# A change to a kernel

A Trainium2 kernel in raw Bass. Each change is traced through the code before it is run; then its result is given, and at the end why.

## The inputs

From the reference program:

~~~python
kernel_name = 'mk_gnn_resnorm_d4_gnn_r32_a93b61'
~~~

The reference program's inputs, by name, type and shape:

~~~text
x: float32 [3125, 256]
src: int32 [50000]
dst: int32 [50000]
edge_attr_50: float32 [50000, 50]
edge_type_2: int32 [50000]
edge_weight: float32 [50000]
L1_gnn_query: float32 [64, 256]
L1_gnn_gate_w1: float32 [512, 256]
L1_gnn_gate_b1: float32 [256]
L1_gnn_gate_w2: float32 [256, 256]
L1_gnn_gate_b2: float32 [256]
L1_gnn_W1: float32 [2, 768, 512]
L1_gnn_q1: float32 [512, 4]
L1_gnn_k1: float32 [512, 4]
L1_gnn_b1: float32 [512]
L1_gnn_W2: float32 [2, 512, 512]
L1_gnn_q2: float32 [512, 4]
L1_gnn_k2: float32 [512, 4]
L1_gnn_b2: float32 [512]
L1_gnn_W3: float32 [2, 512, 128]
L1_gnn_q3: float32 [128, 1]
L1_gnn_k3: float32 [128, 1]
L1_gnn_b3: float32 [128]
L1_gnn_proj_w: float32 [128, 256]
L1_gnn_proj_b: float32 [256]
L2_gnn_aw_W: float32 [256, 256]
L2_gnn_aw_b: float32 [256]
L2_gnn_m1_W: float32 [50, 256]
L2_gnn_m1_b: float32 [256]
L2_gnn_m2_W: float32 [256, 256]
L2_gnn_m2_b: float32 [256]
L2_gnn_o1_W: float32 [256, 256]
L2_gnn_o1_b: float32 [256]
L2_gnn_o2_W: float32 [256, 256]
L2_gnn_o2_b: float32 [256]
L3_gnn_W: float32 [256, 256]
L3_gnn_b: float32 [256]
~~~

## The kernel

This version passes the check below. Parts that the changes do not touch are left out, as marked.

~~~python
from contextlib import ExitStack
import numpy as np
import concourse.bass as bass
from concourse import mybir
F32 = mybir.dt.float32
I32 = mybir.dt.int32
ALU = mybir.AluOpType
ACT = mybir.ActivationFunctionType
AX = mybir.AxisListType
N, E, D = 3125, 50000, 256
P = 125
NT, ET = N // P, E // P
# ... lines 13 to 15 left out
R = 2 * K
KH = R // 2
# ... lines 18 to 28 left out
KS = -(-STEPS // U) * U
NODE_SHIFT = 0.5 / P - 0.5
T = 12
# ... lines 32 to 35 left out
ROUND = 12582912.0
PI_SAFE = 3.1415925
BIG = 1.0e30
def host_constants():
# ... lines 40 to 50 left out
    part, heads = np.arange(H4), np.zeros((H4, 8 + T), np.float32)
# ... lines 52 to 70 left out
    def sem(self, name):
        self.sems.append(self.nc.alloc_semaphore(f"{self.phase}_{name}"))
        return self.sems[-1]
EP, EF = 125, 400
SUBS = 4
WIN = 8
NF = 4
BATCH, NBATCH = 25, 5
SPLIT = 13
def layer0_list(nc, mem, dr, col, turns, wk):
# ... lines 81 to 87 left out
    carry, fresh, rank, place, chunk = (mem.sb(n, [EP, EF]) for n in ("carry", "fresh", "rank", "place", "chunk"))
# ... lines 89 to 95 left out
    NTB = BATCH * SUBS
    inchunk = mem.sb("inchunk", [T100, NTB, WIN])
    picked = [mem.sb(f"picked{q}", [T100, NTB, 64]) for q in range(2)]
    valued = [mem.sb(f"valued{q}", [T100, NTB, WIN, NF]) for q in range(2)]
# ... lines 100 to 106 left out
    psk = mem.ps("k")
    later = [score_buffers(mem, 2, wk[0], 4, psk[:, 0:256]), score_buffers(mem, 3, wk[1], 1, psk[:, 256:512])]
    weights_in, scores, scores_kept = mem.sem("weights_in"), mem.sem("scores"), mem.sem("scores_kept")
# ... lines 110 to 113 left out
    vec = nc.vector
# ... lines 115 to 120 left out
    with nc.Block() as block:
        @block.sync
        def _(sp):
            for t, name in ((raw["src"], "src"), (raw["dst"], "dst"), (th, "edge_weight")):
                sp.dma_start(t[:], dr[name].rearrange("(p f) -> p f", p=EP)).then_inc(landed, 16)
            for t, name in ((ident, "c_ident"), (tri, "c_tri"), (iota, "c_iota")):
                sp.dma_start(t[:], dr[name]).then_inc(landed, 16)
            for n, sc in zip((2, 3), later):
                score_load(nc, sp, sc, dr[f"W{n}_t"], dr[f"L1_gnn_k{n}"], dr[f"L1_gnn_q{n}"], weights_in)
            sp.wait_ge(rho_copied, 2)
            sp.dma_start(dr["rho"].rearrange("(a p) r -> p a r", p=100), rh[:]).then_inc(stored, 16)
            sp.wait_ge(stored, 16)
        @block.vector
        def _(dve):
# ... lines 135 to 240 left out
            def gather(b):
                for h in range(2):
# ... lines 243 to 250 left out
                    for r in range(n):
                        here = flat[:, bass.ds(starts[r], WIN * NF)]
# ... lines 253 to 283 left out
        def _(act):
            act.wait_ge(angles, 1)
            nc.scalar.activation(sn[:], y1[:], ACT.Sin).then_inc(sines, 1)
            nc.scalar.activation(cs[:], y2[:], ACT.Sin).then_inc(sines, 1)
            act.wait_ge(scores, 1)
            for sc in later:
                n = sc["blocks"] * 2 * 2 * sc["heads"]
                nc.scalar.copy(sc["wk"][:].rearrange("p b r s -> p (b r s)"), sc["psk"][:, 0:n]).then_inc(scores_kept, 1)
            act.wait_ge(scores_kept, 2)
            for n in range(6):
                act.wait_ge(turned, n + 1)
                nc.scalar.copy(tp[:, n, :].rearrange("e (p s) -> e s p", s=SUBS),
                               pst[n % 2][0:T100, 0:SUBS * EP].rearrange("e (s p) -> e s p", s=SUBS)).then_inc(copied, 1)
            for n in range(2):
                act.wait_ge(rho_turned, n + 1)
                nc.scalar.copy(rh[:, 4 * n:4 * n + 4, :].rearrange("p a r -> p (a r)"), pst[n][0:100, :]).then_inc(rho_copied, 1)
        @block.tensor
        def _(pe):
# ... lines 302 to 311 left out
            last.then_inc(scores, 1)
# ... lines 313 to 339 left out
def layer0_turn(nc, mem, dr, col, turns, mt):
# ... lines 341 to 365 left out
    vec = nc.vector
    W2 = G // 2 * KH
    blocks = (slice(0, KH), slice(KH, R))
    def flat(ap):
        return ap.rearrange("p n r -> p (n r)")
    with nc.Block() as block:
# ... lines 372 to 397 left out
        def _(dve):
# ... lines 399 to 428 left out
            def grow_x(k, q, lv, h):
                dve.wait_ge(sems["z_made"], k * (2 * (LV - 1)) + 2 * lv - 1 + h)
                here = xc[q][:, h].rearrange("p o n r -> p (o n r)")
                vec.tensor_tensor(here, psz[h][:, 0:2 * W2], here, ALU.add).then_inc(sems["x_grown"], 1)
# ... lines 433 to 495 left out
        def _(act):
# ... lines 497 to 500 left out
            def copy_y(k, n, q):
                rows = blocks[1] if n == LV - 1 else slice(0, R)
                for h in range(2):
                    act.wait_ge(sems["y_made"], k * (2 * LV) + 2 * n + h + 1)
                    to = xc[q][rows, h, 0] if n == 0 else ysb[rows, h]
                    nc.scalar.copy(flat(to), psy[h][rows, 0:W2]).then_inc(sems["y_copied"], 1)
            def fill(k, q):
                act.wait_ge(sems["x_grown"], k * (2 * (LV - 2)) + 2 * LV - 2)
                for b in blocks:
                    nc.scalar.copy(full[b, :, b].rearrange("p (h n) r -> p h n r", h=2), xc[q][b, :, 0]).then_inc(sems["full_made"], 1)
                for h in range(2):
                    act.wait_ge(sems["z_made"], k * (2 * (LV - 1)) + 2 * (LV - 1) - 1 + h)
                    nc.scalar.copy(full[blocks[1], 2 * h:2 * h + 2, blocks[0]],
                                   psz[h][blocks[1], 0:W2].rearrange("p (n r) -> p n r", r=KH)).then_inc(sems["full_made"], 1)
            def copy_r(k, c):
                act.wait_ge(sems["r_made"], k * G + c + 1)
                nc.scalar.copy(rs[:], psr[:, 0:D]).then_inc(sems["r_copied"], 1)
# ... lines 518 to 630 left out
    k["place"], k["value"] = mem.sb("k_place", [P, ET], I32), mem.sb("k_value", [P, ET, 2], I32)
# ... lines 632 to 637 left out
def edge_order(nc, mem, dr, keep):
# ... lines 639 to 659 left out
    cont, single, both = mem.sb("cont", [4, KS + 1]), mem.sb("single", [4, KS]), mem.sb("both", [4, 2, KS])
    heads = mem.sb("heads2", [H4, 8 + T])
# ... lines 662 to 671 left out
    vec = nc.vector
    def tiles(name):
        return dr[name].rearrange("(c p l) -> p c l", p=EC, l=P)
    with nc.Block() as block:
        @block.sync
        def _(sp):
            for n, t in list(ints.items()) + [("edge_weight", ew)]:
                sp.dma_start(t[:], tiles(n)).then_inc(landed, 16)
            sp.dma_start(ident[:], dr["c_ident"]).then_inc(landed, 16)
            sp.dma_start(tri[:], dr["c_tri"]).then_inc(landed, 16)
            sp.dma_start(iota[:], dr["c_iota"]).then_inc(landed, 16)
            sp.dma_start(column[:], dr["c_column"]).then_inc(landed, 16)
            sp.dma_start(heads[:], dr["c_heads"]).then_inc(landed, 16)
            sp.wait_ge(floats, 1)
            with nc.allow_non_contiguous_dma(reason="one word per edge tile"):
                sp.dma_start(dr["ends"].rearrange("(c p) -> p c", p=EC), f["dst"][:, :, P - 1]).then_inc(stored, 16)
            sp.wait_ge(stored, 16)
            sp.dma_start(lasts[:], dr["ends"].partition_broadcast(P)).then_inc(back, 16)
            sp.wait_ge(blank, 1)
            for name, w in (("qe", 8), ("qe1", 2)):
                sp.dma_start(dr[name][0:E, :].rearrange("(p r) s -> p (r s)", p=P), zeros[:, 0:E // P * w]).then_inc(stored, 16)
            for r in range(3):
                sp.wait_ge(masked, r + 1)
                sp.dma_start(dr["masks"][r * NR:(r + 1) * NR].rearrange("s p c -> p s c"), mrow[:]).then_inc(mask_out, 16)
            sp.wait_ge(mask_out, 48)
            sp.wait_ge(stored, 48)
        @block.gpsimd
        def _(pool):
            pool.wait_ge(found, 1)
            for t in range(NT):
                nc.gpsimd.indirect_dma_start(
                    out=near_i[:, t, :], out_offset=None, in_=dr["dst"].rearrange("(e l) -> e l", l=P),
                    in_offset=bass.IndirectOffsetOnAxis(ap=tile_i[:, t:t + 1], axis=0)).then_inc(near_in, 16)
        @block.vector
        def _(dve):
# ... lines 707 to 714 left out
            vec.tensor_scalar(node[:], iota[0:P, 0:NT], float(P), column[0:P, 0:1], ALU.mult, ALU.add)
# ... lines 716 to 723 left out
            for b in range(0, NT, NB):
# ... lines 725 to 727 left out
                vec.tensor_reduce(tile_of[:, b:b + NB], less[:], AX.X, ALU.add)
                dve.drain()
            vec.tensor_scalar(clamped[:], tile_of[:], float(ET - 1), None, ALU.min)
# ... lines 731 to 735 left out
            vec.scalar_tensor_tensor(row[:], f["edge_type_2"][:], float(N), f["src"][:], ALU.mult, ALU.add)
            vec.tensor_scalar(d1[:], fd[:], 1.0, None, ALU.add)
            vec.tensor_scalar(lo[:], fd[:, :, 0], 1.0 / P, NODE_SHIFT, ALU.mult, ALU.add)
            vec.tensor_scalar(hi[:], fd[:, :, P - 1], 1.0 / P, NODE_SHIFT, ALU.mult, ALU.add)
            dve.drain()
            vec.tensor_scalar(lo[:], lo[:], ROUND, -ROUND, ALU.add, ALU.add)
            vec.tensor_scalar(hi[:], hi[:], ROUND, -ROUND, ALU.add, ALU.add)
# ... lines 743 to 753 left out
            vec.tensor_scalar(tmp[:], tmp[:], ROUND, None, ALU.add)
            dve.drain()
            vec.tensor_scalar(tmp[:], tmp[:], -ROUND, None, ALU.add)
            vec.tensor_scalar(ew[:], ew[:], float(np.float32(np.pi / 10.0)), float(np.pi / 2), ALU.mult, ALU.add)
# ... lines 758 to 771 left out
            for c in range(NEC):
                vec.tensor_scalar(at_or_past[:, c], iota[0:EC, 0:KS], start[:, c:c + 1], None, ALU.is_ge)
                vec.tensor_scalar(gapb[:, c], one[:, c], gap[:, c:c + 1], None, ALU.mult)
                vec.tensor_scalar(eid[:, c], one[:, c], column[0:EC, 0:1], float(EC * c - 1), ALU.add, ALU.add)
# ... lines 776 to 783 left out
            for n, dst in enumerate((nk, valid, steps, None, None, keep["cut"], None)):
# ... lines 785 to 788 left out
                elif n == 1:
# ... lines 790 to 792 left out
                    vec.tensor_scalar(valid[:], valid[:], float(1 - NT), float(NT - 1), ALU.mult, ALU.add)
# ... lines 794 to 800 left out
                    vec.tensor_scalar(apart[:], apart[:], float(NT), float(NT), ALU.mult, ALU.min)
                    dve.drain()
                    vec.tensor_tensor(keep["part"][:], apart[:], ends_of[:, :, :, 0], ALU.max)
                elif n == 2:
                    vec.scalar_tensor_tensor(steps[:], nk[:], -float(P), ps, ALU.mult, ALU.add).then_inc(taken, 1)
                    dve.drain()
                    vec.tensor_scalar(keep["dloc"][:, 0:KS], steps[:], -1.0, None, ALU.add)
                    vec.tensor_scalar(spread[:], steps[:].rearrange("p (s t) -> p s t", t=T).unsqueeze(2).broadcast_to(
# ... lines 809 to 825 left out
            for sums, op in ((lower, ALU.is_lt), (equal, ALU.is_equal)):
                for b in range(0, NT, NB):
# ... lines 828 to 830 left out
                    vec.tensor_reduce(sums[:, b:b + NB], less[:, :, 0:P], AX.X, ALU.add)
                    dve.drain()
            vec.scalar_tensor_tensor(lower[:], tile_of[:], float(P), lower[:], ALU.mult, ALU.add)
            vec.tensor_scalar(equal[:], equal[:], 0.0, None, ALU.is_gt)
            vec.tensor_scalar(node[:], node[:], float(E), None, ALU.add)
# ... lines 836 to 863 left out
            for r in range(3):
# ... lines 865 to 867 left out
                for at, edge in ((P + 1, 0), (2 * P + 1, P - 1)):
                    vec.tensor_tensor(differ[:], dl, dl[:, :, edge:edge + 1].broadcast_to([H4, NR, P]), ALU.not_equal)
# ... lines 870 to 876 left out
                vec.tensor_tensor(differ[:], iota[0:H4, 0:P].unsqueeze(1).broadcast_to([H4, NR, P]),
                                  dl[:, :, 0:1].broadcast_to([H4, NR, P]), ALU.is_equal)
                dve.drain()
                vec.tensor_scalar(mrow[:, :, 3 * P + 1:MW], differ[:], heads[:, 8:9], None, ALU.mult)
# ... lines 881 to 883 left out
        def _(act):
            act.wait_ge(cosine, 1)
            nc.scalar.activation(cut[:], ew[:], ACT.Sin).then_inc(cosine, 1)
# ... lines 887 to 921 left out
def gate_weights(mem):
    return dict(pr=projection_buffers(mem, 6, 512, 4), gw1=mem.sb("gw1", [128, 4, D]), gw2=mem.sb("gw2", [128, 2, D]),
                gb1=mem.sb("gb1", [128, 2]), gb2=mem.sb("gb2", [128, 2]), gc=mem.sb("gc", [128, 2]),
                qc=mem.sb("qc", [128, 2]), qb=mem.sb("qb", [128, 2, P]), xb=mem.sb("xb", [P, 2, 512]),
                kb=mem.sb("kb", [P, 2, 8]))
def source_order(nc, mem, dr, keep, gate):
    src, tile, lane = mem.sb("src", [P, ET]), mem.sb("tile", [P, ET]), mem.sb("lane", [P, ET])
    hot, running = mem.sb("hot", [P, NT, ET]), mem.sb("running", [P, NT, ET])
    before, count, base = mem.sb("before", [P, NT]), mem.sb("count", [P, NT]), mem.sb("base", [P, NT])
    place, step = mem.sb("place", [P, ET]), mem.sb("step", [P, ET])
    need, wide, ends = mem.sb("need", [NT, 1]), mem.sb("wide", [NT, P]), mem.sb("ends", [NT, 1])
    past = mem.sb("past", [NT, KS])
    blank = mem.sb("blank", [P, KS, 2], I32)
    iota, tri, ones = mem.sb("iota", [128, 512]), mem.sb("tri", [128, 128]), mem.sb("ones", [P, P])
    ps_lanes, ps_total, ps_first, ps_end, ps_step = (mem.ps(n) for n in ("lanes", "total", "first", "end", "step"))
    landed, blanked, cleared, counted, totals, spread, started, passed, listed = (mem.sem(n) for n in (
        "landed", "blanked", "cleared", "counted", "totals", "spread", "begun", "passed", "listed"))
# ... lines 939 to 944 stand in the diff
        @block.sync
        def _(sp):
            sp.dma_start(iota[:], dr["c_iota"]).then_inc(landed, 16)
            sp.dma_start(tri[:], dr["c_tri"]).then_inc(landed, 16)
            with nc.allow_non_contiguous_dma(reason="short vectors"):
                sp.dma_start(gate["qc"][:], dr["L1_gnn_query"][0].rearrange("(b p) -> p b", p=128)).then_inc(weights_in, 16)
                sp.dma_start(gate["gb1"][:], dr["L1_gnn_gate_b1"].rearrange("(b p) -> p b", p=128)).then_inc(weights_in, 16)
                sp.dma_start(gate["gb2"][:], dr["L1_gnn_gate_b2"].rearrange("(b p) -> p b", p=128)).then_inc(weights_in, 16)
            sp.dma_start(gate["gw1"][:], dr["L1_gnn_gate_w1"].rearrange("(b p) o -> p b o", p=128)).then_inc(weights_in, 16)
            sp.dma_start(gate["gw2"][:], dr["L1_gnn_gate_w2"].rearrange("(b p) o -> p b o", p=128)).then_inc(weights_in, 16)
            projection_load(nc, sp, pr, dr["L1_gnn_W1"], dr["W1_t"], dr["L1_gnn_k1"], dr["L1_gnn_q1"], weights_in)
            sp.wait_ge(blanked, 1)
            sp.dma_start(dr["grouped"].rearrange("(p s) c -> p (s c)", p=P), blank[:].rearrange("p s c -> p (s c)")).then_inc(
                cleared, 16)
            sp.wait_ge(cleared, 16)
            sp.wait_ge(weights_in, 16 * LOADS)
        @block.tensor
        def _(pe):
# ... lines 963 to 972 left out
            for o in range(2):
                for b in range(2):
                    last = mm(pr["psk"][:, 128 + o:129 + o], gate["gw1"][:, 2 + b, 128 * o:128 * o + 128], gate["qc"][:, b:b + 1],
                              start=(b == 0), stop=(b == 1))
            last.then_inc(gate_c, 1)
            pe.wait_ge(query_rows, 1)
            for r in range(2):
                for b in range(2):
                    mm(pr["psx"][r][0:P, :], gate["qb"][:, b, :], pr["w"][:, 2 + b, r, :], start=(b == 0), stop=(b == 1))
            score_weights(nc, pr).then_inc(scores, 1)
            pe.wait_ge(scaled, 1)
            for r in range(2):
                for b in range(2):
                    last = mm(pr["psk"][0:P, 256 + 8 * r:264 + 8 * r], gate["qb"][:, b, :], pr["wk"][:, 2 + b, r, :],
                              start=(b == 0), stop=(b == 1))
            last.then_inc(bias_made, 1)
        @block.vector
        def _(dve):
# ... lines 991 to 998 left out
            vec.tensor_scalar(tile[:], src[:], 1.0 / P, NODE_SHIFT, ALU.mult, ALU.add)
            vec.tensor_copy(keep["value"][:, :, 0], keep["dst_tile"][:])
            dve.drain()
            vec.tensor_scalar(tile[:], tile[:], ROUND, -ROUND, ALU.add, ALU.add)
            dve.wait_ge(landed, 32)
            dve.drain()
            vec.tensor_tensor(hot[:], tile[:].unsqueeze(1).broadcast_to([P, NT, ET]),
                              iota[0:P, 0:NT].unsqueeze(2).broadcast_to([P, NT, ET]), ALU.is_equal)
            vec.scalar_tensor_tensor(lane[:], tile[:], -float(P), src[:], ALU.mult, ALU.add)
            dve.drain()
            flat = hot[:].rearrange("p b t -> p (b t)")
            vec.tensor_tensor_scan(running[:].rearrange("p b t -> p (b t)"), flat, flat, 0.0, ALU.add, ALU.max)
            vec.tensor_copy(keep["value"][:, :, 1], lane[:])
            dve.drain()
            vec.tensor_copy(before[:, 1:NT], running[:, 0:NT - 1, ET - 1])
            dve.drain()
            vec.tensor_tensor(count[:], running[:, :, ET - 1], before[:], ALU.subtract)
# ... lines 1016 to 1020 left out
            vec.tensor_scalar(need[:], need[:], ROUND, -ROUND, ALU.add, ALU.add)
            dve.drain()
            vec.tensor_scalar(wide[:], ones[0:NT, 0:P], need[:, 0:1], None, ALU.mult)
            dve.drain()
            dve.nop().then_inc(spread, 1)
            dve.wait_ge(started, 1)
            vec.tensor_tensor(ends[:], ps_end[0:NT, 0:1], need[:], ALU.add)
            vec.tensor_scalar(base[:], ps_first[0:P, 0:NT], float(P), -1.0, ALU.mult, ALU.add)
            dve.drain()
            vec.tensor_scalar(past[:], iota[0:NT, 0:KS], ends[:, 0:1], None, ALU.is_ge)
            vec.tensor_tensor(base[:], base[:], before[:], ALU.subtract)
            dve.drain()
            dve.nop().then_inc(passed, 1)
            dve.wait_ge(weights_in, 16 * LOADS)
            for b in range(2):
                vec.tensor_scalar(gate["qb"][:, b, :], wide_ones[:], gate["qc"][:, b:b + 1], None, ALU.mult)
            dve.drain()
# ... lines 1038 to 1072 stand in the diff
            out=dr["grouped"], out_offset=bass.IndirectOffsetOnAxis(ap=keep["place"][:, t:t + 1], axis=0),
            in_=keep["value"][:, t, :], in_offset=None).then_inc(sem, 16)
def put_queries(nc, qe, keep, t, qsb, sem):
    nc.gpsimd.indirect_dma_start(
        out=qe, out_offset=bass.IndirectOffsetOnAxis(ap=keep["q_row"][:, t:t + 1], axis=0),
        in_=qsb[:, t].rearrange("p r h -> p (r h)"), in_offset=None).then_inc(sem, 16)
def node_tiles(nc, keep, first, count):
    _, tiles = nc.values_load_multi_w_load_instructions(
        keep["nk"][0:1, bass.ds(first, count)], engines=(mybir.EngineType.DVE,), min_val=0, max_val=NT - 1,
        skip_runtime_bounds_check_because="node tiles of steps are made on chip within 0 and NT - 1")
    return tiles
def part_tiles(nc, keep, s, engine):
    parts = T // HF
    _, values = nc.values_load_multi_w_load_instructions(
        keep["part"][:].rearrange("o s p -> o (s p)")[:, bass.ds(s * parts, parts)], engines=(engine,), min_val=0, max_val=NT,
        skip_runtime_bounds_check_because="parts are made on chip as tile numbers below NT, or NT")
    return values
def attention(nc, mem, dr, keep, agg, heads, width, layer, coming):
    H, W = heads, width // heads
    F, HT, PART = H * (W + 1), heads * T, P * 2 * heads
# ... lines 1093 to 1110 left out
    hot = mem.sb("hot", [H4, 8 + T])
    ones, zero = mem.sb("ones4", [4, 1]), mem.sb("zero", [P, 1])
    sc, al = mem.sb("sc", [P, H, T]), mem.sb("al", [P, H, T])
    both, dw = mem.sb("both", [HT, 2 * P]), mem.sb("dw", [HT, P + 1])
# ... lines 1115 to 1133 left out
    vec, mm = nc.vector, nc.tensor.matmul
    PARTS = T // HF
    coming_in = nm("coming_in")
    with nc.Block() as block:
        @block.gpsimd
        def _(pool):
            for c in range(NEC):
                nc.gpsimd.indirect_dma_start(
                    out=first[:, c].rearrange("p r h -> p (r h)"), out_offset=None, in_=q_table,
                    in_offset=bass.IndirectOffsetOnAxis(ap=keep["first"][:, c:c + 1], axis=0)).then_inc(first_in, 16)
            for step in range(STEPS):
                q, j = step // T % 3, step % T
                if step >= 3 * T and step % HF == 0:
                    pool.wait_ge(summed, step - 2 * T + HF)
                nc.gpsimd.indirect_dma_start(
                    out=gx[:, q, j, :], out_offset=None, in_=table, in_offset=bass.IndirectOffsetOnAxis(
                        ap=keep["row_step"][:, step:step + 1], axis=0)).then_inc(x_in[q], 16)
        @block.sync
        def _(sp):
# ... lines 1153 to 1157 left out
            sp.dma_start(hot[:], dr["c_heads"]).then_inc(landed, 16)
# ... lines 1159 to 1194 left out
        def _(act):
# ... lines 1196 to 1198 left out
            def scale(s, q):
                act.wait_ge(weights_made, s + 1)
                for j in range(T):
                    for h in range(H - 1 if j < shared * HF else H):
                        here = gx[:, q, j, h * (W + 1):(h + 1) * (W + 1)]
                        last = nc.scalar.activation(here, here, ACT.Copy, scale=wt[q][:, h, j:j + 1])
                    last.then_inc(acted, 1)
            act.wait_ge(blank, 1)
            for h in range(H):
                act.wait_ge(q_summed, h + 1)
                nc.scalar.copy(qs[:, :, h], psw[h % 2][0:P, 0:KS]).then_inc(q_taken, 1)
            nc.scalar.activation(agg[:, 0:spread_tiles, 0:F], zero[:].unsqueeze(2).broadcast_to([P, spread_tiles, F]),
# ... lines 1211 to 1221 left out
        def _(pe):
# ... lines 1223 to 1227 left out
            def list_ends(s):
                pe.wait_ge(ends_made, s + 1)
                pe.nop().then_inc(held, 1)
                for n in range(2):
                    last = mm(psc[0:H, n * T:n * T + T], lhs[:, n, :], hot[0:HT, 8:8 + T], start=True, stop=True)
# ... lines 1233 to 1248 left out
            def sums(s, q, p, together):
                n = s * T + p * HF
                for j in range(HF):
# ... lines 1252 to 1259 left out
                    for half in range(banks):
                        at = p * HF + j
                        last = mm(psa[b][0:P, half, 0:BF], sel[:, 0, p, j, :], gx[:, q, at, half * BF:(half + 1) * BF],
# ... lines 1263 to 1305 left out
        def _(dve):
# ... lines 1307 to 1340 left out
            def spread_in_tiles(s, q, landings):
# ... lines 1342 to 1347 left out
                vec.tensor_tensor(lhs[:], hot[0:HT, 0:H].unsqueeze(1).broadcast_to([HT, 2, H]),
                                  both[:, P - 1:P + 1].unsqueeze(2).broadcast_to([HT, 2, H]), ALU.mult).then_inc(ends_made, 1)
            def spread_over_tiles(s):
                here = bass.ds(s * T, T)
                dve.wait_ge(ends_listed, s + 1)
                vec.tensor_tensor_scan(state_f[:, bass.ds(s * T + 1, T)], keep["ntile"][0:H, 0, here], psc[0:H, 0:T],
                                       state_f[:, bass.ds(s * T, 1)], ALU.add, ALU.max)
                vec.tensor_tensor_scan(state_b[:, T - 1::-1], keep["ntile"][0:H, 1, here],
# ... lines 1356 to 1360 left out
                vec.tensor_tensor(wide[:], carry[:].unsqueeze(2).broadcast_to([H, 2, H, T]),
                                  ident[0:H, 0:H].unsqueeze(1).unsqueeze(3).broadcast_to([H, 2, H, T]), ALU.mult).then_inc(
# ... lines 1363 to 1389 left out
            def last_head(s, q, p, loads=False):
                tiles = None
                if p < shared:
                    here = gx[:, q, p * HF:p * HF + HF, (H - 1) * (W + 1):F]
# ... lines 1394 to 1405 left out
            def add(n, b, tile, steps):
                dve.wait_ge(summed, n + steps + T)
                here = agg[:, bass.ds(tile, 1), 0:F].rearrange("p o (b f) -> p (o b) f", b=banks)
                vec.tensor_tensor(here, psa[b][0:P, :, 0:BF], here, ALU.add).then_inc(added, steps)
                dve.drain()
            def grow_and_add(n, tile, steps):
                dve.wait_ge(summed, n + steps + T)
                here = agg[:, bass.ds(tile, 1), 0:F].rearrange("p o f -> p (o f)")
# ... lines 1414 to 1471 left out
def rows(ap, t, base=0):
# ... lines 1473 to 1478 left out
    vec = nc.vector
# ... lines 1480 to 1489 left out
    vec = nc.vector
# ... lines 1491 to 1494 left out
def projection_buffers(mem, blocks, width, heads):
    outs = width // 128
    return dict(blocks=blocks, width=width, heads=heads, outs=outs,
                w=mem.sb("w", [128, blocks, 2, width]), wt=mem.sb("wt", [128, outs, 2, blocks * 128]),
                qk=mem.sb("qk", [128, outs, 2, heads]), wk=mem.sb("wk", [128, blocks, 2, 2 * heads]),
                psx=[mem.ps(f"x{r}") for r in range(2)], psk=mem.ps("k"))
def score_buffers(mem, n, wk, heads, psk):
    outs = {4: 4, 1: 1}[heads]
    return dict(blocks=4, heads=heads, outs=outs, wk=wk, psk=psk, wt=mem.sb(f"wt{n}", [128, outs, 2, 512]),
                qk=mem.sb(f"qk{n}", [128, outs, 2, heads]))
# ... lines 1505 to 1518 left out
def score_weights(nc, pr):
    heads, outs = pr["heads"], pr["outs"]
# ... lines 1521 to 1524 left out
                last = nc.tensor.matmul(pr["psk"][:, at:at + 2 * heads], pr["wt"][:, o, r, b * 128:b * 128 + 128],
                                        pr["qk"][:, o].rearrange("p s h -> p (s h)"), start=(o == 0),
                                        stop=(o == outs - 1))
    return last
def take_score_weights(nc, pr):
    n = pr["blocks"] * 2 * 2 * pr["heads"]
    return nc.vector.tensor_copy(pr["wk"][:].rearrange("p b r s -> p (b r s)"), pr["psk"][:, 0:n])
def table_row(pr, xsb, r):
    H, W = pr["heads"], pr["width"] // pr["heads"]
# ... lines 1534 to 1537 left out
def nodes_gate(nc, mem, dr, keep, mt, gate):
    LAST, GN, RING = len(GROUPS) - 1, 4, 3
    pr, gw1, gw2, gc, gb2, xb, kb = (gate[n] for n in ("pr", "gw1", "gw2", "gc", "gb2", "xb", "kb"))
    psx = [pr["psx"], [mem.ps(f"x{r}b") for r in range(2)]]
# ... lines 1542 to 1558 left out
    vec, mm = nc.vector, nc.tensor.matmul
# ... lines 1560 to 1565 left out
    with nc.Block() as block:
# ... lines 1567 to 1616 left out
        def _(pool):
            nc.gpsimd.memset(power[:], -0.5).then_inc(powered, 1)
            pool.wait_ge(powered, 1)
            def root(g):
                pool.wait_ge(var_made, g + 1)
                nc.gpsimd.tensor_tensor(rsd[:, tiles(g)], var[:, tiles(g)], power[:, 0:len(GROUPS[g])], ALU.pow).then_inc(
                    rsd_made, 1)
            root(0)
            root(1)
            for g in range(LAST + 1):
                for j, t in enumerate(GROUPS[g]):
                    if j == min(2, len(GROUPS[g]) - 1) and g + 2 <= LAST:
                        root(g + 2)
                    group_edges(nc, pool, dr, keep, range(6 * t, 6 * t + 6), grouped)
                    pool.wait_ge(taken, t + 1)
                    put_queries(nc, dr["qe"], keep, t, qsb, put)
            pool.wait_ge(grouped, 16 * 6 * NT)
            pool.wait_ge(put, 16 * NT)
        @block.tensor
        def _(pe):
# ... lines 1637 to 1677 left out
            def table(t):
# ... lines 1679 to 1682 left out
                blocks = [(x0t[:, g % 2, 0, at:at + P], 0), (x0t[:, g % 2, 1, at:at + P], 1), (x1t[:, g % 2, 0, at:at + P], 4),
# ... lines 1684 to 1713 left out
        def _(act):
            def take_x1(g):
# ... lines 1716 to 1719 left out
                nc.scalar.copy(x1t[:, g % 2, :, 0:n], psg[:, :, 0:n]).then_inc(x1t_made, 1)
# ... lines 1721 to 1726 left out
            def gate(g):
# ... lines 1728 to 1734 left out
            def take_x0(g):
# ... lines 1736 to 1739 left out
                nc.scalar.copy(x0[:, 0:n].rearrange("p t c -> p (t c)"), psg[0:P].rearrange("p b c -> p (b c)")[:, 0:n * D]).then_inc(
# ... lines 1741 to 1747 left out
        def _(dve):
            def residual(k):
# ... lines 1750 to 1752 left out
                here = slice(some.start, some.stop)
                vec.tensor_tensor(xn[:, here], psy[0:P, 0:len(some), :], xn[:, here], ALU.add).then_inc(y_taken, 1)
# ... lines 1755 to 1768 left out
            def gate(g):
# ... lines 1770 to 1775 left out
            def take(t):
# ... lines 1777 to 1782 left out
                scores = pr["psk"][0:P, 0:16].rearrange("p (r s) -> p r s", r=2)
# ... lines 1784 to 1813 left out
def nodes_attend(nc, mem, dr, keep, agg, bias, w, wk, width, heads, first):
    F, H = width, heads
    FW, RING, RAW, AHEAD = F + H, 3, 4, 3
    pr = dict(w=w, wk=wk, heads=H, width=F, psx=[mem.ps(f"x{r}") for r in range(2)], psk=mem.ps("k"))
    psx = [pr["psx"], [mem.ps(f"x{r}b") for r in range(2)]]
    psk, pst = [pr["psk"], mem.ps("kb")], [mem.ps(f"t{q}") for q in range(2)]
# ... lines 1820 to 1831 left out
    vec, mm = nc.vector, nc.tensor.matmul
    xw = (dr["xw"] if H == 4 else dr["xw1"]).rearrange("(r n) c -> n r c", r=2)
    SCATTERS, BEFORE = (3, 6 * NT) if first else (2, 9 * NT)
    with nc.Block() as block:
# ... lines 1836 to 1858 left out
        def _(pool):
            for t in range(NT):
                group_edges(nc, pool, dr, keep, range(BEFORE + SCATTERS * t, BEFORE + SCATTERS * (t + 1)), grouped)
                pool.wait_ge(taken, t + 1)
                put_queries(nc, dr["qe" if H == 4 else "qe1"], keep, t, qsb, put)
            pool.wait_ge(grouped, 16 * SCATTERS * NT)
            pool.wait_ge(put, 16 * NT)
# ... lines 1866 to 1901 left out
        def _(act):
# ... lines 1903 to 1908 left out
            def take_rest(t):
                if H == 4:
# ... lines 1911 to 1913 left out
                    nc.scalar.copy(table_row(pr, xsb[:, t % RING], 1)[:, :, 0:F // H], heads_of(pr, psx[t % 2][1][0:P, 0:F])).then_inc(
# ... lines 1915 to 1940 left out
        def _(dve):
            def attend(t):
                here = agg[:, t, 0:4 * 129].rearrange("p (h c) -> p h c", c=129)
# ... lines 1944 to 1959 left out
            def take(t):
# ... lines 1961 to 1967 left out
                scores = psk[t % 2][0:P, 0:4 * H].rearrange("p (r s) -> p r s", r=2)
# ... lines 1969 to 1995 left out
def nodes_mix(nc, mem, dr, keep, agg, weights):
# ... lines 1997 to 2003 left out
    xa, xb = mem.sb("xa", [P, NT, D]), mem.sb("xb", [P, NT, D])
# ... lines 2005 to 2014 left out
    vec, mm = nc.vector, nc.tensor.matmul
# ... lines 2016 to 2019 left out
    with nc.Block() as block:
        @block.sync
        def _(sp):
            for g in range(LAST + 1):
                if g:
                    sp.wait_ge(x_in, 32 * g)
                sp.dma_start(xa[:, tiles(g)], by_node("x0", g)).then_inc(x_in, 16)
                sp.dma_start(xb[:, tiles(g)], by_node("x1", g)).then_inc(x_in, 16)
            for g in range(LAST + 1):
                sp.wait_ge(x2_made, g + 1)
                sp.dma_start(by_node("x2", g), xa[:, tiles(g)]).then_inc(x2_out, 16)
                sp.wait_ge(h2_made, g + 1)
                sp.dma_start(by_node("h2", g), hsb[:, g % 2, 0:len(GROUPS[g])]).then_inc(h2_out[g % 2], 16)
            sp.wait_ge(x2_out, 16 * (LAST + 1))
            sp.wait_ge(h2_out[0], 16 * (LAST // 2 + 1))
            sp.wait_ge(h2_out[1], 16 * ((LAST + 1) // 2))
        @block.gpsimd
        def _(pool):
            nc.gpsimd.memset(power[:], -0.5).then_inc(powered, 1)
            pool.wait_ge(powered, 1)
            def root(out, x, g, made, done):
                n = len(GROUPS[g])
                pool.wait_ge(made, g + 1)
                nc.gpsimd.tensor_tensor(out[:, tiles(g)], x[:, tiles(g)], power[:, 0:n], ALU.pow).then_inc(done, 1)
            at = iter(range(11 * NT, 14 * NT))
            for n in range(6):
                group_edges(nc, pool, dr, keep, (next(at),), grouped)
            for g in range(LAST + 1):
                root(inv, ssm, g, squared, inv_made)
                for n in range(4):
                    group_edges(nc, pool, dr, keep, (next(at),), grouped)
                root(rsd, var, g, var_made, rsd_made)
                for n in range(4):
                    group_edges(nc, pool, dr, keep, (next(at),), grouped)
            group_edges(nc, pool, dr, keep, at, grouped)
            pool.wait_ge(grouped, 16 * 3 * NT)
# ... lines 2056 to 2107 left out
        def _(act):
            def take_turned(g):
                n = len(GROUPS[g]) * P
                act.wait_ge(turned, g + 1)
                if g >= 2:
                    act.wait_ge(o_made, g - 1)
                nc.scalar.activation(ht[:, g % 2, 0:n], pst[:, 0:n], ACT.Relu).then_inc(ht_made, 1)
            def take_table(g):
                n = len(GROUPS[g])
                act.wait_ge(x2_turned, g + 1)
                if g:
                    act.wait_ge(table, g)
                nc.scalar.copy(x2t[:, :, 0:n * P], psu[:, :, 0:n * P]).then_inc(x2t_made, 1)
            take_turned(0)
            take_turned(1)
            for g in range(LAST + 2):
                if g + 1 < LAST:
                    take_turned(g + 2)
                if g:
                    take_table(g - 1)
        @block.vector
        def _(dve):
# ... lines 2130 to 2145 left out
            def take_table(g):
# ... lines 2147 to 2150 left out
                vec.tensor_tensor(hsb[:, g % 2, 0:n], psh[0:P, 0:n, :], ab[:].unsqueeze(1).broadcast_to([P, n, D]), ALU.add).then_inc(
# ... lines 2152 to 2198 left out
    _, values = nc.values_load_multi_w_load_instructions(
        keep["part"][:].rearrange("o s p -> o (s p)")[:, bass.ds(first, count)], engines=(engine,), min_val=0, max_val=NT,
        skip_runtime_bounds_check_because="parts are made on chip as tile numbers below NT, or NT")
# ... lines 2202 to 2213 left out
def filter_sum(nc, mem, dr, keep, agg, coming):
# ... lines 2215 to 2221 left out
    half = mem.sb("half", [128, 1])
# ... lines 2223 to 2231 left out
    e_in, hot_in = ([mem.sem(f"{n}{q}") for q in range(2)] for n in ("e", "hot"))
    coming_in = mem.sem("coming_in")
    vec, mm = nc.vector, nc.tensor.matmul
# ... lines 2235 to 2244 left out
    with nc.Block() as block:
        @block.gpsimd
        def _(pool):
            for step in range(STEPS):
                j, n = step % HF, step // HF
                if j == 0 and n >= LAP:
                    pool.wait_ge(ms_made, n - LAP + 1)
                nc.gpsimd.indirect_dma_start(
                    out=gx[:, n % LAP, j, :], out_offset=None, in_=dr["h2"], in_offset=bass.IndirectOffsetOnAxis(
                        ap=keep["src_step"][:, step:step + 1], axis=0)).then_inc(x_in[n % LAP], 16)
# ... lines 2255 to 2336 left out
        def _(act):
            def log(parts):
# ... lines 2339 to 2344 left out
                for x, lg, made in parts[::-1]:
                    nc.scalar.activation(lg[:], lg[:], ACT.Ln, scale=0.5, bias=half[0:lg.shape[0], :]).then_inc(made, 1)
# ... lines 2347 to 2362 left out
        def _(dve):
# ... lines 2364 to 2370 left out
            def make_f2(i, r):
                if runs(i, r):
                    dve.wait_ge(filt, i * LAP + r + 1)
                    vec.tensor_tensor(f2[r % 2][:], ps2[0:P], mb[:].unsqueeze(1).broadcast_to([P, HF, D]), ALU.add).then_inc(
# ... lines 2375 to 2382 left out
            def add(i, r, tile):
                def one(to, j):
                    here = agg[:, bass.ds(to, 1), 0:D].rearrange("p o f -> p (o f)")
# ... lines 2386 to 2419 left out
def nodes_filter(nc, mem, dr, keep, agg, weights):
# ... lines 2421 to 2424 left out
    half = mem.sb("half", [128, 1])
# ... lines 2426 to 2436 left out
    vec, mm = nc.vector, nc.tensor.matmul
# ... lines 2438 to 2441 left out
    with nc.Block() as block:
        @block.sync
        def _(sp):
            for g in range(LAST + 1):
                if g:
                    sp.wait_ge(x_in, 16 * g)
                sp.dma_start(xr[:, tiles(g)], by_node("x2", g)).then_inc(x_in, 16)
            for g in range(LAST + 1):
                sp.wait_ge(x3_made, g + 1)
                sp.dma_start(by_node("x3", g), xr[:, tiles(g)]).then_inc(x3_out, 16)
                sp.wait_ge(h3_made, g + 1)
                sp.dma_start(by_node("h3", g), hs[:, g % 2, 0:len(GROUPS[g])]).then_inc(h3_out[g % 2], 16)
            sp.wait_ge(x3_out, 16 * (LAST + 1))
            sp.wait_ge(h3_out[0], 16 * (LAST // 2 + 1))
            sp.wait_ge(h3_out[1], 16 * ((LAST + 1) // 2))
        @block.gpsimd
        def _(pool):
            nc.gpsimd.memset(power[:], -0.5).then_inc(powered, 1)
            pool.wait_ge(powered, 1)
            group_edges(nc, pool, dr, keep, range(14 * NT, 14 * NT + 8), grouped)
            for g in range(LAST + 1):
                pool.wait_ge(var_made, g + 1)
                nc.gpsimd.tensor_tensor(rsd[:, tiles(g)], var[:, tiles(g)], power[:, 0:len(GROUPS[g])], ALU.pow).then_inc(
                    rsd_made, 1)
                group_edges(nc, pool, dr, keep, range(14 * NT + 8 + 6 * g, 14 * NT + 14 + 6 * g), grouped)
            pool.wait_ge(grouped, 16 * 50)
# ... lines 2468 to 2527 left out
        def _(act):
            nc.scalar.preload_act_table_set("natural_log_exp_and_others")
            act.wait_ge(blank, 1)
            def take_turned(g):
# ... lines 2532 to 2535 left out
                nc.scalar.copy(at[:, :, 0:n], psa[:, :, 0:n]).then_inc(at_made, 1)
            def log(g):
# ... lines 2538 to 2543 left out
                nc.scalar.activation(lg[:, :, 0:n], lg[:, :, 0:n], ACT.Ln, scale=0.5, bias=half[:]).then_inc(log_made, 1)
            def take_rows(g):
# ... lines 2546 to 2549 left out
                nc.scalar.copy(x3t[:, :, 0:n], psa[:, :, 0:n]).then_inc(x3t_made, 1)
# ... lines 2551 to 2561 left out
        def _(dve):
# ... lines 2563 to 2601 left out
            def take_table(g):
# ... lines 2603 to 2606 left out
                vec.tensor_tensor(hs[:, g % 2, 0:n, 0:D], psh[0:P, 0:n, :], b3[:].unsqueeze(1).broadcast_to([P, n, D]), ALU.add).then_inc(
# ... lines 2608 to 2622 left out
def source_mean(nc, mem, dr, keep, agg):
    W, RING = D + 1, 4
# ... lines 2625 to 2637 left out
    vec = nc.vector
# ... lines 2639 to 2641 left out
    with nc.Block() as block:
        @block.sync
        def _(sp):
            sp.dma_start(grouped[:].rearrange("p s c -> p (s c)"), dr["grouped"].rearrange("(p s) c -> p (s c)", p=P)).then_inc(
                listed, 16)
            sp.dma_start(iota[:], dr["c_iota"]).then_inc(landed, 16)
            sp.dma_start(x3[:], by_node("x3")).then_inc(x3_in, 16)
            for g in range(NT // GROUP):
                sp.wait_ge(made, g + 1)
                tiles = slice(g * GROUP, (g + 1) * GROUP)
                sp.dma_start(by_node("out")[:, tiles], res[:, tiles]).then_inc(done, 16)
            sp.wait_ge(done, 16 * (NT // GROUP))
        @block.gpsimd
        def _(pool):
            pool.wait_ge(listed, 16)
            for step in range(STEPS):
                h, j = step // HF, step % HF
                if h >= RING and j == 0:
                    pool.wait_ge(summed, (h - RING + 2) * HF)
                nc.gpsimd.indirect_dma_start(
                    out=gx[:, h % RING, j, :], out_offset=None, in_=dr["h3"], in_offset=bass.IndirectOffsetOnAxis(
                        ap=grouped[:, step, 0:1], axis=0)).then_inc(x_in[h % RING], 16)
        @block.tensor
        def _(pe):
            pe.nop().then_inc(summed, HF)
            def sums(h, i, q):
                pe.wait_ge(sel_made, h + 1)
                pe.wait_ge(added, h + 1)
                pe.wait_ge(x_in[q], i * (16 * HF) + 16 * HF)
                for j in range(HF):
                    nc.tensor.matmul(pss[q % 2][0:P, j, 0:W], sel[:, q % 2, j, :], gx[:, q, j, :], start=True,
                                     stop=True).then_inc(summed, 1)
            with pe.Fori(0, TURNS) as i:
                for q in range(RING):
                    sums(i * RING + q, i, q)
            for q in range(LEFT):
                sums(TURNS * RING + q, TURNS, q)
        @block.scalar
        def _(act):
            act.wait_ge(var_made, 1)
            nc.scalar.activation(root[:], root[:], ACT.Sqrt).then_inc(root_made, 1)
        @block.vector
        def _(dve):
# ... lines 2685 to 2688 left out
            def add(h, q):
# ... lines 2690 to 2692 left out
                for j in range(HF):
                    dve.wait_ge(summed, h * HF + (HF + j + 1))
                    here = agg[:, bass.ds(tiles[j], 1), 0:W].rearrange("p o f -> p (o f)")
# ... lines 2696 to 2737 left out
def build(nc, dr):
# ... lines 2739 to 2747 left out
    with phase("keep") as keeper:
        mt = keeper.sb("mt", [128, 2, D])
        wk = [keeper.sb(f"wk{n}", [128, 4, 2, 2 * heads]) for n, heads in ((2, 4), (3, 1))]
# ... lines 2751 to 2757 left out
        keep = edge_lists(keeper)
# ... lines 2759 to 2762 left out
        with phase("weights") as held:
            gate = gate_weights(held)
# ... lines 2765 to 2769 left out
        for n, width, heads in ((1, 512, 4), (2, 128, 1)):
# ... lines 2771 to 2812 left out
~~~

## The check

Each version is built for the chip and then run in the instruction-level simulator with its race detector on. The run must end, and the outputs must be finite and agree with the reference within bounds. A version can fail by a data race, a semaphore race, a deadlock, NaN or inf, wrong values, a read of memory that it has not written, or a refusal by the build. The simulator fills memory that was never written with NaN and refuses most reads of bytes that still belong to an earlier tile.

## Change 1, to the kernel above

~~~diff
--- before.py
+++ after.py
@@ -939,6 +939,8 @@
     weights_in, gate_c, scores, query_rows, scaled, bias_made = (mem.sem(n) for n in (
         "weights_in", "gate_c", "scores", "query_rows", "scaled", "bias_made"))
     wide_ones = mem.sb("wide_ones", [128, P])
+    scores_kept, based, valued = mem.sem("scores_kept"), mem.sem("based"), mem.sem("valued")
+    DV = 16
     vec, mm, pr = nc.vector, nc.tensor.matmul, gate["pr"]
     LOADS = PROJECTION_LOADS + 5
     with nc.Block() as block:
@@ -1038,35 +1040,59 @@
             dve.nop().then_inc(query_rows, 1)
             vec.tensor_tensor(base[:], ps_lanes[0:P, 0:NT], base[:], ALU.add)
             dve.drain()
-            vec.tensor_tensor(running[:], running[:], base[:].unsqueeze(2).broadcast_to([P, NT, ET]), ALU.add)
-            dve.drain()
-            vec.tensor_tensor(running[:], running[:], hot[:], ALU.mult)
+            dve.nop().then_inc(based, 1)
+            here = running[:, 0:DV, :]
+            vec.tensor_tensor(here, here, base[:, 0:DV].unsqueeze(2).broadcast_to([P, DV, ET]), ALU.add)
+            dve.drain()
+            vec.tensor_tensor(here, here, hot[:, 0:DV, :], ALU.mult)
+            dve.wait_ge(valued, 1)
             dve.wait_ge(listed, 1)
             vec.tensor_scalar(keep["bucket"][:], ps_step[0:1, 0:KS], float(NT - 1), None, ALU.min)
-            dve.wait_ge(gate_c, 1)
-            dve.wait_ge(scores, 1)
-            vec.tensor_tensor(gate["gc"][:], pr["psk"][:, 128:130], gate["gb1"][:], ALU.add)
-            take_score_weights(nc, pr)
-            dve.drain()
+            dve.drain()
+            left = NT
+            while left > 2:
+                half = left // 2
+                vec.tensor_tensor(running[:, 0:half, :], running[:, 0:half, :], running[:, left - half:left, :], ALU.add)
+                dve.drain()
+                left -= half
+            vec.tensor_tensor(place[:], running[:, 0, :], running[:, 1, :], ALU.add)
+            dve.drain()
+            vec.tensor_scalar(step[:], place[:], 1.0 / P, NODE_SHIFT, ALU.mult, ALU.add)
+            dve.drain()
+            vec.tensor_scalar(step[:], step[:], ROUND, -ROUND, ALU.add, ALU.add)
+            dve.drain()
+            vec.scalar_tensor_tensor(place[:], step[:], -float(P), place[:], ALU.mult, ALU.add)
+            dve.drain()
+            vec.scalar_tensor_tensor(keep["place"][:], place[:], float(KS), step[:], ALU.mult, ALU.add)
+            dve.wait_ge(scores_kept, 2)
+            vec.tensor_tensor(gate["gc"][:], gate["gc"][:], gate["gb1"][:], ALU.add)
+            dve.drain()
+        @block.gpsimd
+        def _(pool):
+            pool.wait_ge(based, 1)
+            here = running[:, DV:NT, :]
+            nc.gpsimd.tensor_tensor(here, here, base[:, DV:NT].unsqueeze(2).broadcast_to([P, NT - DV, ET]), ALU.add)
+            pool.drain()
+            nc.gpsimd.tensor_tensor(here, here, hot[:, DV:NT, :], ALU.mult).then_inc(valued, 1)
+        @block.scalar
+        def _(act):
+            act.wait_ge(scores, 1)
+            n = pr["blocks"] * 2 * 2 * pr["heads"]
+            nc.scalar.copy(pr["wk"][:].rearrange("p b r s -> p (b r s)"), pr["psk"][:, 0:n]).then_inc(scores_kept, 1)
+            nc.scalar.copy(gate["gc"][:], pr["psk"][:, 128:130]).then_inc(scores_kept, 1)
+            act.wait_ge(scores_kept, 2)
             for b in range(2):
-                vec.tensor_scalar(pr["w"][:, 4 + b], pr["w"][:, 4 + b], gate["qc"][:, b:b + 1], None, ALU.mult)
-                vec.tensor_scalar(pr["wk"][:, 4 + b], pr["wk"][:, 4 + b], gate["qc"][:, b:b + 1], None, ALU.mult)
-            dve.drain()
-            dve.nop().then_inc(scaled, 1)
-            vec.tensor_reduce(place[:], running[:].rearrange("p b t -> p t b"), AX.X, ALU.add)
-            dve.drain()
-            vec.tensor_scalar(step[:], place[:], 1.0 / P, NODE_SHIFT, ALU.mult, ALU.add)
-            dve.drain()
-            vec.tensor_scalar(step[:], step[:], ROUND, -ROUND, ALU.add, ALU.add)
-            dve.drain()
-            vec.scalar_tensor_tensor(place[:], step[:], -float(P), place[:], ALU.mult, ALU.add)
-            dve.drain()
-            vec.scalar_tensor_tensor(keep["place"][:], place[:], float(KS), step[:], ALU.mult, ALU.add)
-            dve.wait_ge(bias_made, 1)
+                for r in range(2):
+                    nc.scalar.mul(pr["w"][:, 4 + b, r], pr["w"][:, 4 + b, r], gate["qc"][:, b:b + 1])
+                last = nc.scalar.mul(pr["wk"][:, 4 + b].rearrange("p r s -> p (r s)"), pr["wk"][:, 4 + b].rearrange("p r s -> p (r s)"),
+                                     gate["qc"][:, b:b + 1])
+            act.drain()
+            act.nop().then_inc(scaled, 1)
             for r in range(2):
-                vec.tensor_copy(gate["xb"][:, r, :], pr["psx"][r][0:P, :])
-            vec.tensor_copy(gate["kb"][:].rearrange("p r s -> p (r s)"), pr["psk"][0:P, 256:272])
-            dve.drain()
+                nc.scalar.copy(gate["xb"][:, r, :], pr["psx"][r][0:P, :])
+            act.wait_ge(bias_made, 1)
+            nc.scalar.copy(gate["kb"][:].rearrange("p r s -> p (r s)"), pr["psk"][0:P, 256:272])
+            act.drain()
 def group_edges(nc, pool, dr, keep, tiles, sem):
     for t in tiles:
         nc.gpsimd.indirect_dma_start(
~~~

### Trace

1. The hunks, in order.
   - Setup: new semaphores `scores_kept`, `based`, `valued`; the constant `DV = 16`.
   - Vector: `based` is raised after `base`. The add and mult on `running` cover only buckets 0 to 15. The 25-way `tensor_reduce` becomes a halving tree, and `place`/`step` move up. The work on `psk`, `w`, `wk`, `xb`, `kb` leaves, and `gc` is added in place.
   - GpSimd: new stream on `running[:, 16:25, :]`.
   - Scalar: new stream reading `psk` and `psx`, and writing `wk`, `gc`, `w`, `xb`, `kb`.

2. GpSimd operands before `pool.wait_ge(based, 1)`. Vector writes `base` from `ps_lanes`, then runs `dve.drain()` and `dve.nop().then_inc(based, 1)`. `running` and `hot` were written and drained much earlier on that queue, so all three are complete when `based` is 1. The increment sits on a nop, which by itself signals no completion; the drain before it supplies that. The operands are SBUF [125, 9, 400] views, with `base` broadcast by a zero step. GpSimd touches no PSUM here.

3. Overlap of the halves. Vector's `here` is `running[:, 0:16, :]` and GpSimd's is `running[:, 16:25, :]`, bytes 0 to 25599 and 25600 to 39999 per partition. They are disjoint. `base` and `hot` are only read by both. The shared SBUF port costs time alone.

4. Could the GpSimd mult read stale sums? The Trainium skill's GPSIMD page warns that consecutive Pool instructions do not synchronise the eight cores when one reads partitions that another wrote. Here each partition reads its own data, and `pool.drain()` stands between add and mult. The mult carries `.then_inc(valued, 1)`, which fires when all cores have completed.

5. Vector's tree against those writes. `dve.wait_ge(valued, 1)` precedes it, and `dve.drain()` after the `bucket` instruction covers Vector's own mult. Trips by hand:
   - left 25, half 12: 0..11 += 13..24, left 13.
   - left 13, half 6: 0..5 += 7..12, left 7.
   - left 7, half 3: 0..2 += 4..6, left 4.
   - left 4, half 2: 0..1 += 2..3, left 2.
   
   The loop stops and `place` is row 0 plus row 1. The odd middle rows 12, 6 and 3 survive into the next trip and are added there. No row is lost or counted twice. The second input never overlaps the output, and each trip ends in a drain. At most one bucket per edge is nonzero after the mask, so changing the order of addition changes no bit.

6. `place` chain. `step` from `place`, drain, rounding, drain, the subtraction, drain, then `keep["place"]`. These are the removed lines in the same order. The last write is followed by the `gc` add and a drain.

7. The removed waits. Vector lost `gate_c`, `scores` and `bias_made`; their readers moved to Scalar, which waits on `scores` and `bias_made` but not on `gate_c`. Is the read of `psk[:, 128:130]` ordered? The matmul that increments `gate_c` is issued before `score_weights(nc, pr).then_inc(scores, 1)` on the same queue. The Trainium skill's TensorE page says that matmuls start and complete in program order, so `scores` implies the `gate_c` results. A semaphore nobody waits on is no ambiguous wait.

8. Scalar reads `w`, `qc` and `qk`-derived scores without a wait on `weights_in`. Vector ran `dve.wait_ge(weights_in, 16 * LOADS)`, then made `qb`, then raised `query_rows`; TensorE waits on `query_rows` before the `psx` matmuls and `scores`; Scalar waits on `scores`. The chain covers the loads of `w` and `qc`. `gb1` is read by Vector after its own wait.

9. Does scaling `w[:, 4 + b]` collide with TensorE? The `psx` matmuls read `w[:, 2 + b]`, blocks 2 and 3, and precede `scores`; the bias matmuls read `wk[:, 2 + b]` after `scaled`. Scalar writes blocks 4 and 5 only. The raw `wk` copy covers 6·2·2·4 = 96 columns, and `act.wait_ge(scores_kept, 2)` separates it from the in-place `mul`. `act.drain()` and the nop then raise `scaled`, so TensorE sees a complete `wk`.

10. PSUM banks. TensorE's last `psk` write before `scaled` is the score group. Scalar's two `psk` reads complete before `scores_kept` is 2, hence before `scaled` allows the bias matmuls into columns 256 to 271. Scalar's `kb` read waits on `bias_made`. While the bias matmuls write `psk`, Scalar reads `psx[0]` and `psx[1]`, which are other tiles: five named tiles plus x0, x1 and k fill eight banks. `psx` results precede `scores`. Vector's `ps_step` read meanwhile is on yet another tile.

11. `gc`. Scalar copies it from PSUM and increments `scores_kept`; Vector waits for 2 and then adds `gb1` in place. Scalar's scale operand is `gate["qc"]`, not `gc`, so no later Scalar access meets this write. The two increments total 2, and both waits need both.

12. Deadlock walk. Vector raises `query_rows` and `based` before any new wait. GpSimd needs only `based`; Scalar needs `scores`, and TensorE needs `query_rows`, then `scaled`. Scalar raises `scaled` with nothing from Vector after `query_rows`. The wait for `listed` stood ahead of the `gate_c` wait already, and nothing new lies behind it; TensorE's lines that raise it are left out. No cycle appears.

13. Legality. `nc.scalar.mul` takes a [128, 1] SBUF scale: the Trainium skill's ScalarE page allows per-partition pointers for scale, though whether the builder's `mul` passes one is not printed elsewhere. The shapes [128, 512] and [128, 16] match. Copies to `xb` are [125, 512] and to `kb` [125, 16]. No new tensor is allocated, and three semaphores are small.

14. Weighing. The riskiest new access is Scalar's read of `psk[:, 128:130]` without `gate_c`, closed by `score_weights(nc, pr).then_inc(scores, 1)` behind it in matmul order. The split of `running` is closed by `dve.wait_ge(valued, 1)`. The residual doubt is the pointer form of `mul` and the unseen lines. The forecast is a pass.

Verdict before the run: it passes the check (chance of passing: 86 in 100).

### Result

The version passed the check.

## Why change 1 passed

A near version failed with a data race:

~~~text
PsumBankConflict: PSUM bank conflict (core 0): DVE READ(weights_k_ps) and the earlier PE WRITE(weights_k_ps) both use PSUM bank 2, partitions 0-31, and nothing orders them: the earlier instruction is PE instruction #3640 and engine DVE is only synchronized with PE instructions through #3636.
Prior Instruction I-3803 :  PE Matmult out=[dt.float32@weights_k_ps_set+264:[[512, 125], [1, 8]]] in=[dt.float32@weights_wk_sb_set+56:[[96, 128], [1, 8]], dt.float32@weights_qb_sb_set+125:[[250, 128], [1, 125]]] start_tensor_calc=False stop_tensor_calc=True tile_size=(128, 128) tile_position=(0, 0)  update:S[bucket_bias_made]++1
[cut]
~~~

From that version to this one:

~~~diff
--- before.py
+++ after.py
@@ -1065,6 +1065,6 @@
             dve.drain()
             vec.scalar_tensor_tensor(keep["place"][:], place[:], float(KS), step[:], ALU.mult, ALU.add)
-            dve.wait_ge(scores, 1)
-            vec.tensor_tensor(gate["gc"][:], pr["psk"][:, 128:130], gate["gb1"][:], ALU.add)
+            dve.wait_ge(scores_kept, 2)
+            vec.tensor_tensor(gate["gc"][:], gate["gc"][:], gate["gb1"][:], ALU.add)
             dve.drain()
         @block.gpsimd
@@ -1080,6 +1080,6 @@
             n = pr["blocks"] * 2 * 2 * pr["heads"]
             nc.scalar.copy(pr["wk"][:].rearrange("p b r s -> p (b r s)"), pr["psk"][:, 0:n]).then_inc(scores_kept, 1)
-            act.wait_ge(query_rows, 1)
-            act.wait_ge(scores_kept, 1)
+            nc.scalar.copy(gate["gc"][:], pr["psk"][:, 128:130]).then_inc(scores_kept, 1)
+            act.wait_ge(scores_kept, 2)
             for b in range(2):
                 for r in range(2):
~~~

The rule, from the skill's PSUM page and the simulator's message, is that two engines on one PSUM bank and quadrant must be ordered. The weak place is the read of `pr["psk"][:, 128:130]`, because the bias matmuls write columns 256 to 271 of the same tile once `scaled` is raised.

In the near version Vector made that read late, after the `place` chain, behind only `dve.wait_ge(scores, 1)`. Scalar waited for `query_rows` and its own `wk` copy, and could raise `scaled` before Vector's read. The message names #3640, the bias matmul that increments `bucket_bias_made`; Vector was synchronised only through #3636. Four bias matmuls end at #3640, so #3636 is likely the last score matmul.

Here Scalar makes the read with `nc.scalar.copy(gate["gc"][:], pr["psk"][:, 128:130])`, and `act.wait_ge(scores_kept, 2)` makes both `psk` copies complete before `scaled`. Vector then adds `gb1` to `gc` in SBUF and leaves `psk` alone. Before the change, Vector read `psk`, drained and raised `scaled` itself, so its own queue held the order.

The simulator pass leaves the chip not run, but the semaphore chain is the ordering that the page asks for.

The trace in hindsight. The forecast was right. Step 10 decided it: "Scalar's two `psk` reads complete before `scores_kept` is 2, hence before `scaled` allows the bias matmuls". That is the ordering the near version lacked.

Step 12 has false words: "nothing new lies behind it", of `listed`. `dve.wait_ge(scores_kept, 2)` is new and stands behind it; no cycle follows, since Scalar needs nothing from Vector after `query_rows`.

Step 14 ranks the missing `gate_c` wait as the risk of the `psk` read; the near run shows the later bias matmuls are the sharper one.

The result settles step 13's doubt about `mul` with a [128, 1] operand for the builder and simulator. Step 12 rested on left-out TensorE lines for `listed`.

To carry over. When a PSUM read moves away from the engine that releases the next matmuls into that bank, check that the release waits for the read to complete, even where the columns differ.
